# A change to a kernel

A Trainium2 kernel in raw Bass. Each change is traced through the code before it is run; then its result is given, and at the end why.

## The inputs

From the reference program:

~~~python
kernel_name = 'mk_macaron_d1_jaxref_r8_0da64a'
_drawn_inputs = setup_inputs
def setup_inputs(seed: int=0):
    np.random.seed(seed)
    _w = jnp.asarray
    def _L0_attn_setup():
        import jax, jax.numpy as jnp
        import numpy as np
        BATCH, SEQ, D_EMBED, N_HEADS, D_HEAD = (1, 256, 128, 16, 64)
        MASK_VAL = 10000000000.0
        key = jax.random.key(seed)
        ks = jax.random.split(key, 5)
        s = 1.0 / np.sqrt(D_EMBED).astype(np.float32)
        return {'x': jax.random.normal(ks[0], (BATCH, SEQ, D_EMBED), jnp.float32), 'W_Q': jax.random.normal(ks[1], (N_HEADS, D_HEAD, D_EMBED), jnp.float32) * s, 'W_K': jax.random.normal(ks[2], (N_HEADS, D_HEAD, D_EMBED), jnp.float32) * s, 'W_V': jax.random.normal(ks[3], (N_HEADS, D_HEAD, D_EMBED), jnp.float32) * s, 'W_O': jax.random.normal(ks[4], (N_HEADS, D_EMBED, D_HEAD), jnp.float32) * s}
    _L0_attn_in = _L0_attn_setup()
    def _L0_ffn_setup():
        import jax, jax.numpy as jnp
        import numpy as np
        NEG_INF = jnp.float32(-1000000000.0)
        def _router(x, Wr, br, top_k=2):
            logits = jnp.einsum('bsd,de->bse', x, Wr) + br
            _, top_idx = jax.lax.top_k(logits, top_k)
            num_experts = logits.shape[-1]
            mask = jnp.any(top_idx[..., None] == jnp.arange(num_experts), axis=-2)
            sparse_logits = jnp.where(mask, logits, NEG_INF)
            weights = jax.nn.softmax(sparse_logits, axis=-1)
            return (weights, top_idx, mask)
        key = jax.random.key(seed)
        ks = jax.random.split(key, 8)
        B, S, D, E, H = (4, 256, 128, 8, 512)
        sd = 1.0 / np.sqrt(D)
        sh = 1.0 / np.sqrt(H)
        x = jax.random.normal(ks[0], (B, S, D), dtype=jnp.float32)
        Wr = jax.random.normal(ks[1], (D, E), dtype=jnp.float32) * sd
        br = jnp.zeros((E,), dtype=jnp.float32)
        W1 = jax.random.normal(ks[2], (E, D, H), dtype=jnp.float32) * sd
        b1 = jnp.zeros((E, H), dtype=jnp.float32)
        W2 = jax.random.normal(ks[3], (E, H, D), dtype=jnp.float32) * sh
        b2 = jnp.zeros((E, D), dtype=jnp.float32)
        return {'x': x, 'Wr': Wr, 'br': br, 'W1': W1, 'b1': b1, 'W2': W2, 'b2': b2}
    _L0_ffn_in = _L0_ffn_setup()
    _d = {'L0_attn_x': _L0_attn_in['x'], 'L0_attn_W_Q': _L0_attn_in['W_Q'], 'L0_attn_W_K': _L0_attn_in['W_K'], 'L0_attn_W_V': _L0_attn_in['W_V'], 'L0_attn_W_O': _L0_attn_in['W_O'], 'L0_ffn_Wr': _L0_ffn_in['Wr'], 'L0_ffn_br': _L0_ffn_in['br'], 'L0_ffn_W1': _L0_ffn_in['W1'], 'L0_ffn_b1': _L0_ffn_in['b1'], 'L0_ffn_W2': _L0_ffn_in['W2'], 'L0_ffn_b2': _L0_ffn_in['b2']}
    _x0 = _d['L0_attn_x']
    _d['L0_attn_x'] = jax.random.normal(jax.random.fold_in(jax.random.key(seed), 1), (8, 512, 128), dtype=_x0.dtype)
    del _x0
    return _d
def setup_inputs(seed=0):
    import zlib
    import numpy as np
    out = dict(_drawn_inputs(seed))
    spreads = {'L0_ffn_br': (0.0, 0.1), 'L0_ffn_b1': (0.0, 0.1), 'L0_ffn_b2': (0.0, 0.1)}
    factors = {}
    for name, (base, spread) in spreads.items():
        noise = np.random.default_rng([zlib.crc32(name.encode()), seed]).standard_normal(out[name].shape)
        drawn = base * np.exp(spread * noise) if base else spread * noise
        out[name] = jnp.asarray(drawn.astype(out[name].dtype))
    for name, factor in factors.items():
        out[name] = (out[name] * factor).astype(out[name].dtype)
    return out
~~~

## The kernel

This version passes the check below. Parts that the changes do not touch are left out, as marked.

~~~python
import concourse.bass as bass
from concourse import mybir
from contextlib import ExitStack
def macaron_block_kernel(
    nc: bass.Bass,
    x: bass.AP,
    w_q: bass.AP,
    w_k: bass.AP,
    w_v: bass.AP,
    w_o: bass.AP,
    w_r: bass.AP,
    b_r: bass.AP,
# ... lines 13 to 17 left out
):
    fp32 = mybir.dt.float32
    fp32r = mybir.dt.float32r
    bf16 = mybir.dt.bfloat16
    i32 = mybir.dt.int32
    ALU = mybir.AluOpType
    ACT = mybir.ActivationFunctionType
    AX = mybir.AxisListType
    P = 128
    BATCH, SEQ, D = x.shape
    HEADS, DH, _ = w_q.shape
    TOKENS = BATCH * SEQ
    TILES = TOKENS // P
    QT = SEQ // P
    PAIRS = HEADS // 2
    STEPS = BATCH * PAIRS
    EXPERTS, _, HIDDEN = w_1.shape
    CHUNKS = HIDDEN // P
    TOP = 2
    SCALE = float(DH) ** -0.5
    EPS = 1e-5
    MASKED = -1e10
    R = 2
    TS = R * P
    ROW = D + 16
    TOK, BEST, GATE1, STEP = range(D, D + 4)
    EARLY = 8
    NTS = [0, (TOP * TOKENS + EXPERTS * (TS - 1)) // TS]
    def full_tiles(batches):
        return -(-(TOP * batches * SEQ - EXPERTS * (TS - 1)) // TS)
    def whole_by(batches):
        return -(-(TOP * batches * SEQ - EARLY * P - EXPERTS * (TS - 1)) // TS)
    SEEN = range(3, 7)
    ORDERED = whole_by(SEEN[-1])
    UNITS_LEFT = (TOP * TOKENS - EARLY * P + EXPERTS * (P - 1)) // P
    LATE_HALVES = EXPERTS + 1 if (UNITS_LEFT - EXPERTS) % 2 else EXPERTS
    LAST_FULL = (UNITS_LEFT - LATE_HALVES) // 2 - ORDERED
    FIRST_NEEDED = EXPERTS - 1
    LAST_KINDS = [1] * FIRST_NEEDED + [0] * FIRST_NEEDED + [1] * (LATE_HALVES - FIRST_NEEDED) + [0] * (LAST_FULL - FIRST_NEEDED)
    HALVES = [1] * EARLY + [0] * ORDERED + LAST_KINDS
    NTS[0] = len(HALVES)
    FIRST = [0, NTS[0]]
    RESULTS = [sum(P if h else TS for h in HALVES[:n]) for n in range(NTS[0] + 1)]
    assert TOP * 2 * SEQ - EXPERTS * (P - 1) > (EARLY - 1) * P and whole_by(SEEN[0]) > 0
    LANDED = {0: 2, EARLY: SEEN[0], **{EARLY + whole_by(b - 1): b for b in SEEN[1:]}, EARLY + ORDERED: BATCH}
    def half(f, n):
        return f == 0 and HALVES[n] == 1
    def halved(c):
        return c < NTS[0] and HALVES[c] == 1
    def side(f, n):
# ... lines 68 to 75 stand in the diff
    FIRST_DONE = TABLES[0][2][0] + 2 * FIRST_NEEDED
    assert SEQ == 2 * TS and FIRST_DONE < NTS[0]
    def done_after(b):
        return max(TABLES[1][-1][0] + EXPERTS, (TOP * (b + 1) * SEQ + EXPERTS * (TS - 1)) // TS)
    XRING, WRING, YRING = 3, 3, 16
    BEHIND = 5
    UNDERWAY = 8
    BLANK_AT = 9
    WHOLE_AT, LAST_AT, NORM_AT = 1, 9, NTS[0] - 2
    FETCH_AT, COMBINE_AT = 34, 35
    LAST_PUT_AT = 9
    ctx = ExitStack()
    with ctx:
        def sb(name, shape, dt=fp32):
            return ctx.enter_context(nc.sbuf_tensor(name, shape, dt))
        def sem(name):
            return ctx.enter_context(nc.semaphore(name))
        ident = sb("ident", [P, P])
        causal = sb("causal", [P, SEQ])
        before_bf = sb("before_bf", [P, P], bf16)
        ones_bf = sb("ones_bf", [P, P], bf16)
        ones = sb("ones", [P, P])
        wq_hi, wk_hi, wv_hi = (sb(f"w{n}_hi", [D, PAIRS * P], fp32r) for n in "qkv")
        wq_lo, wk_lo, wv_lo = (sb(f"w{n}_lo", [D, PAIRS * P], fp32r) for n in "qkv")
        wo_t = sb("wo_t", [P, PAIRS * D])
        w2_sb = sb("w2_sb", [P, EXPERTS * CHUNKS * D])
        b1_t = sb("b1_t", [P, EXPERTS * CHUNKS])
        b2_bc = sb("b2_bc", [P, EXPERTS, D])
        wr_sb = sb("wr_sb", [D, EXPERTS])
        br_bc = sb("br_bc", [P, EXPERTS])
        xg = [sb(f"xg{i}", [P, R * ROW]) for i in range(XRING)]
        w1_raw = [sb(f"w1_raw{i}", [D, HIDDEN]) for i in range(WRING)]
        xr1 = [sb(f"xr1_{i}", [P, QT, ROW])[:, :, :] for i in range(2)]
        xh = [sb(f"xh{i}", [D, P]) for i in range(2)]
        y_sb = [sb(f"y_sb{i}", [P, R, D]) for i in range(YRING)]
        class Lots:
            def __init__(self, name, columns):
                self.columns, self.used = columns, 0
                self.t = sb(name, [P, columns])
            def __call__(self, columns):
                self.used += columns
                assert self.used <= self.columns
                return self.t[:, self.used - columns:self.used]
        xs = sb("xs", [P, TILES, D])
        lot = Lots("arena", 11776)
        xr0 = lot(TILES * ROW).rearrange("p (t d) -> p t d", t=TILES)
        b2g = [[lot(R * D).rearrange("p (r d) -> p r d", r=R) for i in range(4)]]
        lot.used = 0
# ... lines 124 to 160 left out
        WIDE = max(len(batches) for _, batches in UNITS) * QT
# ... lines 162 to 251 left out
        psum = ctx.enter_context(nc.psum_tensor("psum", [P, 8, 512], fp32))
        bank = [psum[:, i, :] for i in range(8)]
        x_loaded = [sem(f"x_loaded{u}") for u in range(U1)]
# ... lines 255 to 265 left out
        chain = sem("chain")
# ... lines 267 to 270 left out
        logits_ps = sem("logits_ps")
# ... lines 272 to 282 left out
        early_ready, early_ps = sem("early_ready"), sem("early_ps")
# ... lines 284 to 324 left out
        max_ready = sem("max_ready")
        exp_done = sem("exp_done")
        inv_ready = sem("inv_ready")
        inv_stored = sem("inv_stored")
        inv_loaded = [sem(f"inv_loaded{i}") for i in range(2)]
        pt_ps = sem("pt_ps")
        pt_act = sem("pt_act")
        pt_dve = sem("pt_dve")
        z_ps = sem("z_ps")
        z_ready = sem("z_ready")
        o_ps = sem("o_ps")
        o_added = sem("o_added")
        def wait(engine, semaphore, value):
            if value > 0:
                engine.wait_ge(semaphore, value)
        S_USES, PT_USES, PT_ACT, PT_DVE, V_PAIRS = 3, 5, 3, 2, 4
        def number_of(engine, table, n, most_it_can_be):
            _, values = nc.values_load_multi_w_load_instructions(
                table[0:1, n:n + 1], engines=[engine], min_val=0, max_val=most_it_can_be,
                skip_runtime_bounds_check_because="the table holds rows of x_slots, and experts clamped to the last")
            return values[0]
        def expert(engine, f, n):
            return number_of(engine, e_i[f], n, EXPERTS - 1)
        def starts_table(f, n):
            return n in [n0 for n0, _, _ in TABLES[f]]
        def table_of(f, n):
            return [n0 <= n < n1 for n0, n1, _ in TABLES[f]].index(True)
        def tables(f, t):
            return f * len(TABLES[0]) + t + 1
        def stored(n):
            return 16 * (n // YRING + 1)
        def last_in_place(j, tiles):
            return [n for n in range(tiles) if n % YRING == j][-1]
        def batch_rows(rows, b):
            return rows[b * SEQ:(b + 1) * SEQ, :].rearrange("(t p) d -> p t d", p=P)
        def unit_tiles(u):
            batches = UNITS[u][1]
            return slice(batches[0] * QT, (batches[-1] + 1) * QT)
        def first_unit(g):
            return [g in batches for _, batches in UNITS[:U1]].index(True)
        def rows_of(u):
            f, batches = UNITS[u]
            return xr1[batches[0] % 2] if f else xr0[:, unit_tiles(u), :]
        SCATTERED = 16 * TOP * QT
        def pair_cols(i):
            return slice(i % PAIRS * P, (i % PAIRS + 1) * P)
        LONG, SHORT, SIDES = bank[0:2], bank[2:4], bank[4:6]
        RING_A, RING_B, RING_C, O_BANK = bank[4:8]
# ... lines 373 to 379 stand in the diff
        TAKEN = bank[4][:, 256:256 + EXPERTS]
        def score_tile(t, h):
            both = (SIDES, SIDES, SHORT, LONG)[t]
            col = 2 * P if t == 0 else 0
            return both[h][:, col:col + (t + 1) * P]
        def turned_bank(i, g):
            if i == STEPS - 1:
                return (RING_B, RING_A, RING_C, RING_B, RING_A)[g]
            return (RING_C, LONG[0], LONG[1], K_BANK if i == STEPS - 2 else Q_BANK, RING_C)[g]
        def four_turned(g):
            return probs_t[:, g * 4 * P:(g + 1) * 4 * P]
        def route_step(b):
            return 5 if b + 1 < BATCH else 4
        def counted(i):
            b, s = divmod(i, PAIRS)
            if s == 0 and b >= 2:
                return b - 2
            return BATCH - 2 if i == STEPS - 2 else None
        TURN_STEP, PUT_STEP, JOIN_STEP = 4, 4, 5
        KEY_STEP, ORDER_STEP, LIST_STEP = 2, 3, 5
        def prob_tile(i, h, t):
            return probs[i % 2][h][:, P_COL[t]:P_COL[t] + (t + 1) * P]
        block = ctx.enter_context(nc.Block())
        @block.sync
        def _(sp):
            def blank_rows(f, row):
                rows = x_slots[f][bass.ds(row, TS), :].rearrange("(p r) d -> p (r d)", r=R)
                return sp.dma_start(rows, blank[:, :])
            x_tiles = x_rows.rearrange("(t p) d -> p t d", p=P)
            for u in range(U1):
                sp.dma_start(xs[:, unit_tiles(u), :], x_tiles[:, unit_tiles(u), :]).then_inc(x_loaded[u], 16)
            sp.dma_start(wq_nat, w_q.rearrange("(j a) h e -> (a h) j e", a=2)).then_inc(w_loaded, 16)
            sp.dma_start(wk_nat, w_k.rearrange("(j a) h e -> (a h) j e", a=2)).then_inc(w_loaded, 16)
            sp.dma_start(wv_nat, w_v.rearrange("(j a) h e -> (a h) j e", a=2)).then_inc(w_loaded, 16)
            sp.dma_start(wo_nat, w_o.rearrange("a e h -> e a h")).then_inc(w_loaded, 16)
            sp.dma_start(b2_bc[:, :, :], b_2.rearrange("(o e) d -> o e d", o=1).broadcast_to([P, EXPERTS, D])).then_inc(w2_loaded, 16)
            sp.dma_start(w2_sb[:, :].rearrange("p (e d) -> p e d", d=D), w_2.rearrange("e (c p) d -> p (e c) d", p=P)).then_inc(w2_loaded, 16)
            sp.wait_ge(zeros_ready, 1)
            for f in range(2):
                blank_rows(f, SPARE).then_inc(blanked[f], 16)
            def blank_ends(f, first, experts):
                _, values = nc.values_load_multi_w_load_instructions(
                    end_i[f][0:1, first:first + experts], engines=[mybir.EngineType.SP], min_val=0, max_val=SPARE - TS,
                    skip_runtime_bounds_check_because="an expert's rows end a tile before its region's end at the latest")
                for row in values:
                    blank_rows(f, row).then_inc(blanked[f], 16)
            known = {}
            def know(f, n):
# ... lines 428 to 502 left out
        def _(pool):
# ... lines 504 to 556 left out
            def put(u, k, t, done):
                f = UNITS[u][0]
# ... lines 559 to 582 left out
            for u in range(U1):
                pool.wait_ge(routed, u + 1)
                for t in range(unit_tiles(u).stop - unit_tiles(u).start):
                    if t % QT == 0:
                        pool.wait_ge(xr_ready, UNITS[u][1][t // QT] + 1)
# ... lines 588 to 597 left out
            for i in range(STEPS):
# ... lines 599 to 612 left out
                if b >= 2 and first <= s < first + QT:
                    pool.wait_ge(routed, U1 + b - 1)
                    for k in range(TOP):
                        put(U1 + b - 2, k, s - first, x_put[b - 2])
            pool.wait_ge(routed, U1 + 7)
            for j in range(TOP * QT):
# ... lines 619 to 624 left out
                put(U1 + 6, j % TOP, j // TOP, x_put[6])
            for n in range(NTS[1]):
                put_results(n)
                if n == LAST_PUT_AT:
                    pool.wait_ge(routed, U1 + 8)
                for j in range(TOP * QT):
                    if n == LAST_PUT_AT + max(j // 2, j - 3):
                        put(U1 + 7, j % TOP, j // TOP, x_put[7])
        @block.scalar
        def _(act):
# ... lines 635 to 637 left out
            def normalise(g):
                for t in range(g * QT, (g + 1) * QT):
                    ins = act.activation(xr0[:, t, 0:D], xs[:, t, :], ACT.Identity, bias=shift[:, t:t + 1], scale=rstd[:, t:t + 1])
                ins.then_inc(xr_ready, 1)
# ... lines 642 to 645 left out
            def take_gates(u):
                act.wait_ge(delta_ready, u + 1)
                width = unit_tiles(u).stop - unit_tiles(u).start
                act.activation(e_delta[:, 0:width], delta[:, 0:width], ACT.Exp).then_inc(exp_delta, 1)
            def take_weights(n):
                act.wait_ge(wt_ps, n + 1)
                cols = slice(n % 2 * 512, (n % 2 + 1) * 512)
                dst = (wq_hi, wk_hi, wv_hi, wo_t)[n // 2]
                act.activation(dst[:, cols], WT_BANKS[n % 3], ACT.Copy, scale=SCALE if n < 2 else 1.0).then_inc(wt_hi_ready, 1)
            def prepare_bias():
                act.wait_ge(bias_ps, 1)
                act.activation(b1_t[:, :], bank[5][:, 0:EXPERTS * CHUNKS], ACT.Copy).then_inc(bias_ready, 1)
# ... lines 658 to 689 left out
            def experts(f):
                for n in range(f, NTS[f]):
# ... lines 692 to 702 left out
                    if f == 1 and n == 8:
                        take_gates(U1 + 7)
# ... lines 705 to 718 left out
                act.wait_ge(max_ready, S_USES * i + use + 1)
                for t in tiles:
                    for h in range(2):
                        ins = act.activation(prob_tile(i, h, t), prob_tile(i, h, t), ACT.Exp, scale=-1.0,
                                             bias=neg_max[i % 2][:, h, t:t + 1], accum_out=row_sum[i % 2][:, h, t:t + 1])
                ins.then_inc(exp_done, 1)
            def transposed(i):
                wait(act, z_ps, i)
                for g in (0, 2, 3):
                    act.wait_ge(pt_ps, PT_USES * i + g + 1)
                    act.activation(four_turned(g), turned_bank(i, g), ACT.Copy).then_inc(pt_act, 1)
            def attention():
                take_k(0)
                take_q(0)
                for c in range(QT - 1):
                    take_v(c, (RING_A, RING_B)[c % 2])
                for i in range(STEPS):
                    b, s = divmod(i, PAIRS)
                    if i == STEPS - 1:
                        act.wait_ge(s_ps, S_USES * (STEPS - 1))
                        high_w(1, 0)
                    if i > 0:
                        transposed(i - 1)
                    if i == STEPS - 1:
                        high_x(1, 0)
                    exps(i, 0, [3])
                    if i + 1 < STEPS:
                        take_k(i + 1)
                        take_q(i + 1)
                    exps(i, 1, [2])
                    if s == TURN_STEP and b + 1 < BATCH:
                        take_for_attention(b + 1, RING_A)
                    if s == route_step(b) and b > 0:
                        take_rows(BATCH + b - 1, RING_A)
                    if i + QT - 1 < STEPS:
                        take_v(i + QT - 1, RING_B)
                    if counted(i) is not None:
                        take_gates(U1 + counted(i))
                    exps(i, 2, [1, 0])
                relu(1, 0)
                transposed(STEPS - 1)
                high_w(1, 1)
                high_x(1, 1)
                high_w(1, 2)
            def normalise_unit(u):
                act.wait_ge(norm_ready, u + 1)
                for g in UNITS[u][1]:
                    normalise(g)
# ... lines 767 to 795 stand in the diff
            experts(1)
            for b in range(BATCH):
                act.wait_ge(combined, b + 1)
                act.dma_start(batch_rows(out_rows, b), xs[:, b * QT:(b + 1) * QT, :]).then_inc(out_stored, 16)
        @block.vector
        def _(dve):
            chained = [0]
            def mark(ins):
                chained[0] += 1
                ins.then_inc(chain, 1)
                return chained[0]
            def after(step):
                dve.wait_ge(chain, step)
            def link(ins):
                after(mark(ins))
            def go_on(work, steps=1):
                for n, _ in enumerate(work):
                    if n + 1 == steps:
                        return
            def finish(work):
                for _ in work:
                    pass
            def chain_of(first, then):
                yield from first
                yield from then
            def measure(tokens, col):
                for n in range(tokens.shape[1]):
                    ins = dve.bn_stats(bn[:, col + n, :], tokens[:, n, :])
                    if n + 1 == tokens.shape[1]:
                        step = mark(ins)
                    yield
                after(step)
            def moments(tiles):
                dve.tensor_tensor(mean[:, tiles], bn[:, tiles, 1], bn[:, tiles, 4], ALU.add)
                dve.tensor_tensor(half_var[:, tiles], bn[:, tiles, 2], bn[:, tiles, 5], ALU.add)
                step = mark(dve.tensor_tensor(ln_t[:, tiles], bn[:, tiles, 1], bn[:, tiles, 4], ALU.subtract))
                yield
                after(step)
                step = mark(dve.tensor_tensor(ln_t[:, tiles], ln_t[:, tiles], ln_t[:, tiles], ALU.mult))
                yield
                after(step)
                dve.tensor_scalar(mean[:, tiles], mean[:, tiles], 0.5, None, ALU.mult)
                step = mark(dve.tensor_scalar(half_var[:, tiles], half_var[:, tiles], -0.5 / D, -0.5 * EPS, ALU.mult, ALU.add))
                yield
                after(step)
                step = mark(dve.scalar_tensor_tensor(out=half_var[:, tiles], in0=ln_t[:, tiles], scalar=-0.125, in1=half_var[:, tiles],
                                                     op0=ALU.mult, op1=ALU.add))
                yield
                after(step)
# ... lines 845 to 866 left out
            def normalise(tokens, dst, col, ready):
                for n in range(tokens.shape[1]):
                    ins = dve.tensor_scalar(dst[:, n, 0:D], tokens[:, n, :], mean[:, col + n:col + n + 1],
                                            rstd[:, col + n:col + n + 1], ALU.subtract, ALU.mult)
                    if n % QT == QT - 1:
                        ins.then_inc(ready, 1)
                    yield
# ... lines 874 to 879 left out
            def take_logits(u, source):
                w = width(u)
                tiles = unit_tiles(u)
                dve.wait_ge(logits_ps, (UNITS[u][1][-1] + 1) + BATCH * UNITS[u][0])
                if UNITS[u][0] == 0:
                    step = mark(dve.tensor_tensor(raw[:, 0:w, :], source[:, tiles.start * EXPERTS:tiles.stop * EXPERTS].rearrange("p (t e) -> p t e", e=EXPERTS),
                                                  wide(rstd[:, tiles], u), ALU.mult))
                    after(step)
                    dve.tensor_tensor(logit[:, 0:w, :], raw[:, 0:w, :], per_expert(br_bc[:, :], u), ALU.add).then_inc(logits_taken, 1)
                else:
                    dve.tensor_tensor(logit[:, 0:w, :], source[:, 0:w * EXPERTS].rearrange("p (t e) -> p t e", e=EXPERTS),
                                      per_expert(br_bc[:, :], u), ALU.add).then_inc(logits_taken, 1)
# ... lines 892 to 935 left out
            def place_rows(u, source):
                f, batches = UNITS[u]
# ... lines 938 to 953 left out
                if f == 1 and u + 1 < len(UNITS):
# ... lines 955 to 1052 left out
            def early_halves():
# ... lines 1054 to 1303 left out
            def experts(f):
# ... lines 1305 to 1309 left out
                for n in range(f, NTS[f]):
# ... lines 1311 to 1322 left out
                    if f == 0 and n == WHOLE_AT:
                        finish(work)
                    if f == 0 and n == WHOLE_AT + 1:
                        finish(whole_ranks())
                    if f == 0 and n == WHOLE_AT + 3:
                        finish(write_first(1))
                        work = last_tiles()
                    if f == 0 and n == LAST_AT:
                        finish(work)
                    if f == 0 and n == LAST_AT + 1:
                        work = last_ranks()
                    if f == 0 and n == LAST_AT + 3:
                        finish(work)
                    if f == 0 and n == LAST_AT + 4:
                        finish(write_first(2))
                        work = find_all()
                    if f == 0 and n == NORM_AT:
                        finish(work)
                        work = first_norm()
                    if f == 1 and n == 2:
                        finish(order_tiles(1, AUX[:, P:]))
                    if f == 1 and n == 3:
                        finish(write_second(1, AUX[:, 2 * P:]))
                        finish(work)
                    if f == 1 and n == 6:
                        take_logits(U1 + 7, AUX)
                        work = choose(U1 + 7)
                    if f == 1 and n == 8:
                        finish(work)
                    if f == 1 and n == 9:
                        work = place_rows(U1 + 7, AUX)
                    if f == 1 and n == 10:
                        finish(work)
                        work = seek_tiles(2)
                    if f == 1 and n == 11:
                        finish(work)
                    if f == 1 and n == 12:
                        finish(compare_tiles(2, AUX))
                    if f == 1 and n == 13:
                        finish(order_tiles(2, AUX[:, P:]))
                    if f == 1 and n == 14:
                        finish(write_second(2, AUX[:, 2 * P:]))
# ... lines 1365 to 1382 left out
                finish(work)
# ... lines 1384 to 1422 left out
            def second_rows(b, col):
                if b >= 2:
                    dve.wait_ge(x_put[b - 2], SCATTERED)
                yield from normalise(batch_of(b), xr1[b % 2], col, xr_ready)
# ... lines 1427 to 1444 left out
            def norms(b):
# ... lines 1446 to 1448 left out
                if b + 1 < BATCH:
                    yield from normalise(batch_of(b + 1), xa[(b + 1) % 2], 0, xa_ready)
                if b > 0:
                    yield from second_rows(b - 1, QT)
            def first_norm():
# ... lines 1454 to 1461 left out
                yield from normalise(batch_of(0), xa[0], 0, xa_ready)
            def attention():
# ... lines 1464 to 1466 left out
                for i in range(STEPS):
# ... lines 1468 to 1484 left out
                    if i == STEPS - 2:
                        finish(work)
# ... lines 1487 to 1493 left out
                    if s == 0 and b > 0:
                        work = next_measures(b)
                        if b >= 2:
                            work = chain_of(place_rows(U1 + b - 2, RING_A), work)
                    if b > 0 and s == route_step(b) + 1:
                        finish(work)
                        take_logits(U1 + b - 1, RING_A)
                        work = choose(U1 + b - 1)
                    if b == BATCH - 1 and s == KEY_STEP:
                        finish(compare_tiles(0, RING_A))
                    if b == BATCH - 1 and s == ORDER_STEP:
                        finish(order_tiles(0, RING_A))
                    if b == BATCH - 1 and s == LIST_STEP:
                        finish(write_second(0, RING_A[:, P:]))
# ... lines 1508 to 1510 left out
                    if i == STEPS - 2:
                        work = place_rows(U1 + BATCH - 2, RING_A)
# ... lines 1513 to 1515 left out
                    if s == route_step(b) + 2 and b + 1 < BATCH:
                        finish(work)
                invert(STEPS - 1)
                transposed(STEPS - 1, 1)
                finish(work)
                transposed(STEPS - 1, 4)
                finish(seek_tiles(1))
# ... lines 1523 to 1526 left out
                finish(compare_tiles(1, AUX))
                take_row(1, 1)
                low_w(1, 2)
                add_out(BATCH - 1)
            def unit_moments(first, last):
                cols = slice(unit_tiles(first).start, unit_tiles(last).stop)
                yield from moments(cols)
                dve.scalar_tensor_tensor(out=shift[:, cols], in0=mean[:, cols], scalar=-1.0, in1=rstd[:, cols],
                                         op0=ALU.mult, op1=ALU.mult).then_inc(norm_ready, 1)
                yield
            def unit_measures(u):
                dve.wait_ge(x_loaded[u], 16)
                yield from measure(xs[:, unit_tiles(u), :], unit_tiles(u).start)
            def name_tiles():
                dve.tensor_scalar(its_expert[:, 0:1], number[:, :], EXPERTS - 1, None, ALU.bitwise_and)
                link(dve.tensor_scalar(its_expert[:, 1:2], number[:, :], 3, None, ALU.logical_shift_right))
                dve.tensor_copy(number_f[:, :], number[:, :])
                link(dve.tensor_copy(place_f[:, :], its_expert[:, :]))
                dve.tensor_scalar(own[:, :], own_row[:, :], place_f[:, 0:1], None, ALU.is_equal)
                dve.tensor_scalar(facts[:, 1:2], place_f[:, 0:1], -1.0, float(EXPERTS), ALU.mult, ALU.add)
                dve.tensor_scalar(begins[:, :], place_f[:, 0:1], float(REGION), None, ALU.mult)
                link(dve.tensor_scalar(place_f[:, 1:2], place_f[:, 1:2], float(TS), None, ALU.mult))
                dve.scalar_tensor_tensor(out=starts[:, :], in0=place_f[:, 1:2], scalar=0.5, in1=begins[:, :], op0=ALU.mult, op1=ALU.add)
                link(dve.tensor_tensor(begins[:, :], begins[:, :], place_f[:, 1:2], ALU.add))
                dve.tensor_scalar(facts[:, 0:1], begins[:, :], -float(SPARE), None, ALU.add)
                dve.tensor_scalar(place_facts[:, 0:1], starts[:, :], -float(SPARE), None, ALU.add)
                dve.tensor_copy(second[:, 1:2], facts[:, 1:2])
                link(dve.tensor_copy(place_facts[:, 1:2], facts[:, 1:2]))
            def side_by_side(*works):
                works = list(works)
                while works:
                    works = [work for work in works if next(work, works) is not works]
            def place_unit(u):
                yield from choose(u)
                yield from weigh(u)
                yield from place_rows(u, bank[4])
            def split_all():
                for n in range(6):
                    split_weights(n)
                    yield
            dve.wait_ge(numbered, 1)
            name_tiles()
            dve.wait_ge(wr_loaded, 16)
            dve.wait_ge(centre_ps, 1)
            dve.scalar_tensor_tensor(out=wr_centred[:, :], in0=AUX[:, 3 * P:3 * P + EXPERTS], scalar=-1.0 / D, in1=wr_sb[:, :],
                                     op0=ALU.mult, op1=ALU.add).then_inc(centred, 1)
            finish(unit_measures(0))
            finish(unit_moments(0, 0))
            dve.wait_ge(const_ready, 2)
# ... lines 1576 to 1591 stand in the diff
            attention()
            experts(1)
            for b in range(2, BATCH):
                finish(combine(b))
        @block.tensor
        def _(pe):
            def transpose_rows(g, rows, dst):
                if g >= BATCH:
                    pe.wait_ge(xr_ready, g + 1)
                for t in range(QT):
                    ins = pe.transpose(dst[:, t * P:(t + 1) * P], rows[:, t, 0:D], ident[:, :])
                ins.then_inc(xrt_ps, 1)
            def logits(g, dst, col, weights=wr_sb):
                pe.wait_ge(xt_taken, g + 1)
                for t in range(QT):
                    to = col + t * EXPERTS
                    ins = pe.matmul(dst[:, to:to + EXPERTS], xt[g % 2][:, t * P:(t + 1) * P], weights[:, :], start=True, stop=True)
                ins.then_inc(logits_ps, 1)
            def turn_tokens(g):
                pe.wait_ge(x_loaded[first_unit(g)], 16)
                wait(pe, xt_taken, g - 1)
                transpose_rows(g, xs[:, g * QT:(g + 1) * QT, :], bank[6 + g % 2])
            def first_logits(g):
                logits(g, LOGIT_BANKS[first_unit(g)], g * QT * EXPERTS, wr_centred)
            def count(u, dst):
                pe.wait_ge(counts_ready, u + 1)
                w = unit_tiles(u).stop - unit_tiles(u).start
                wide = w * EXPERTS
                pe.matmul(dst[:, 0:wide], before_bf[:, :], count_bf[:, 0:wide], start=True, stop=False)
                for t in range(1, w):
                    pe.matmul(dst[:, t * EXPERTS:wide], ones_bf[:, :], count_bf[:, 0:wide - t * EXPERTS],
                              start=False, stop=(t == w - 1))
                for b in range(w // QT):
                    for t in range((b + 1) * QT):
                        ins = pe.matmul(dst[:, wide + b * EXPERTS:wide + (b + 1) * EXPERTS], ones_bf[:, :], count_bf[:, t * EXPERTS:(t + 1) * EXPERTS],
                                        start=(t == 0), stop=(t == (b + 1) * QT - 1))
                ins.then_inc(places_ps, 1)
            def spread_keys(t, dst):
                pe.wait_ge(key_ready, t + 1)
                pe.matmul(dst[:, 0:P], ones[:, :], key_diag[:, :], start=True, stop=True).then_inc(keys_ps, 1)
            def order_tiles(t, dst):
                pe.wait_ge(there_ready, t + 1)
                pe.matmul(dst[:, 0:1], later_bf[:, :], ones_bf[:, 0:1], start=True, stop=True).then_inc(order_ps, 1)
            def list_tiles(t, dst):
                pe.wait_ge(hits_ready, t + 1)
                pe.matmul(dst[:, 8:8 + 3 * NTS[1]], ones[:, :], hits[:, :, :].rearrange("p i n -> p (i n)"), start=True, stop=True).then_inc(facts_ps, 1)
            def order_early():
                pe.wait_ge(early_ready, 1)
                pe.matmul(RANKS0[:, 0:1], before_bf[:, :], there_bf[:, :], start=True, stop=True).then_inc(early_ps, 1)
            def count_early():
                pe.wait_ge(chosen_ready, 1)
                pe.matmul(TAKEN, ones_bf[:, :], taken_bf[:, :], start=True, stop=True).then_inc(taken_ps, 1)
# ... lines 1644 to 1652 left out
            def list_first(t):
                n0, n1, _ = TABLES[0][t]
                w = n1 - n0
                pe.wait_ge(hits0_ready, t + 1)
                parts = 3 if t == 2 else 1
                for i in range(parts):
                    ins = pe.matmul(FACTS0[:, 0:2 * w].rearrange("p (i n) -> p i n", i=2), ones[:, :], hits0[:, i, :, 0:w],
                                    start=(i == 0), stop=(i == parts - 1))
                ins.then_inc(facts0_ps, 1)
            def prepare_bias():
                rows = EXPERTS * CHUNKS
                pe.transpose(bank[5][:, 0:rows], b1_nat, ident[0:rows, 0:rows]).then_inc(bias_ps, 1)
            def prepare_weights(n):
                pe.wait_ge(w_loaded, 64)
                wait(pe, wt_hi_ready, n - 2)
                wait(pe, wt_lo_ready, min(n - 2, 6))
                for a in range(4):
                    j = 4 * (n % 2) + a
                    rows = (wq_nat, wk_nat, wv_nat)[n // 2][:, j, :] if n < 6 else wo_nat[:, 2 * j:2 * j + 2, :].rearrange("e a h -> e (a h)")
                    ins = pe.transpose(WT_BANKS[n % 3][:, a * P:(a + 1) * P], rows, ident[:, :])
                ins.then_inc(wt_ps, 1)
# ... lines 1674 to 1732 left out
            def experts(f):
# ... lines 1734 to 1736 left out
                for n in range(f, NTS[f]):
# ... lines 1738 to 1751 left out
                    if f == 0 and n == WHOLE_AT + 2:
                        list_first(1)
                    if f == 0 and n == LAST_AT:
                        order_last()
                    if f == 0 and n == LAST_AT + 3:
                        list_first(2)
# ... lines 1758 to 1763 left out
                    if f == 1 and n == 4:
                        pe.wait_ge(tabled, tables(1, 1))
                        transpose_rows(15, rows_of(U1 + 7), AUX)
                    if f == 1 and n == 5:
                        logits(15, AUX, 0)
                    if f == 1 and n == 8:
                        pe.wait_ge(logits_taken, U1 + 8)
                        count(U1 + 7, AUX)
# ... lines 1772 to 1804 left out
            def ring_a_taken(i):
# ... lines 1806 to 1810 left out
                if b > 0 and s == route_step(b) + 1:
                    pe.wait_ge(logits_taken, U1 + b)
                if counted(i) is not None:
                    pe.wait_ge(places_taken, U1 + counted(i) + 1)
# ... lines 1815 to 1861 left out
            def attention():
# ... lines 1863 to 1868 left out
                for i in range(STEPS):
# ... lines 1870 to 1876 left out
                    scores(i, 1)
                    scores(i, 0).then_inc(s_ps, 1)
                    if i > 1:
                        project_out(i - 2)
                    if i > 0:
                        pe.wait_ge(exp_done, S_USES * i)
                        transposes(i - 1)
                    pe.wait_ge(max_ready, S_USES * i + 2)
                    if i + 1 < STEPS:
                        project_k(i + 1)
                    pe.wait_ge(max_ready, S_USES * (i + 1))
                    if i + QT - 1 < STEPS:
                        project_v(i + QT - 1, RING_B)
                    if i + 1 < STEPS:
                        wait(pe, pt_act, PT_ACT * i)
                        project_q(i + 1)
                    else:
                        transpose_x(1, 0)
                    if s == TURN_STEP and b + 1 < BATCH:
                        turn_for_attention(b + 1)
                    if b > 0 and s == route_step(b):
                        transpose_rows(BATCH + b - 1, rows_of(U1 + b - 1), RING_A)
                    if b == BATCH - 1 and s == LIST_STEP:
                        list_tiles(0, RING_A[:, P:])
                    if b > 0 and s == route_step(b) + 1:
                        logits(BATCH + b - 1, RING_A, 0)
                    if counted(i) is not None:
                        count(U1 + counted(i), RING_A)
                    if b == BATCH - 1 and s == KEY_STEP:
                        spread_keys(0, RING_A)
                    if b == BATCH - 1 and s == ORDER_STEP:
                        order_tiles(0, RING_A)
                    if i > 0:
                        attend(i - 1)
                pe.wait_ge(max_ready, S_USES * STEPS)
                up(1, 0)
                know(1, 0)
                pe.wait_ge(exp_done, S_USES * STEPS)
                transposes(STEPS - 1)
                project_out(STEPS - 2)
                spread_keys(1, AUX)
                know(1, 1)
                transpose_x(1, 1)
                attend(STEPS - 1)
            def place_unit(u):
                wait(pe, places_taken, u)
                count(u, bank[4])
            pe.wait_ge(ident_ready, 1)
# ... lines 1925 to 1958 stand in the diff
            pe.wait_ge(places_taken, U1)
            pe.wait_ge(wt_hi_ready, 8)
            pe.wait_ge(wt_lo_ready, 6)
            pe.wait_ge(bias_ready, 1)
            pe.wait_ge(w2_loaded, 32)
            experts(0)
            attention()
            experts(1)
_INS = ["L0_attn_x", "L0_attn_W_Q", "L0_attn_W_K", "L0_attn_W_V", "L0_attn_W_O", "L0_ffn_Wr", "L0_ffn_br",
        "L0_ffn_W1", "L0_ffn_b1", "L0_ffn_W2", "L0_ffn_b2"]
_OUTS = [((8, 512, 128), "float32")]
def kernel(**inputs):
    import numpy as _np
    import concourse.bacc as _bacc
    from concourse import mybir as _mybir
    from concourse.bass_utils import run_bass_kernel_spmd as _run
    nc = _bacc.Bacc("TRN2", target_bir_lowering=False, num_devices=1)
    arrays, args = {}, []
    for name in _INS:
        a = _np.ascontiguousarray(inputs[name])
        arrays[f"in_{name}_dram"] = a
        args.append(nc.dram_tensor(f"in_{name}_dram", a.shape, _mybir.dt.from_np(a.dtype), kind="ExternalInput").ap())
    for i, (shape, dtype) in enumerate(_OUTS):
        dt = _mybir.dt.from_np(_np.dtype(dtype))
        args.append(nc.dram_tensor(f"out_{i}_dram", shape, dt, kind="ExternalOutput").ap())
    macaron_block_kernel(nc, *args)
    r = _run(nc, [arrays], core_ids=[0])
    return r.results[0]["out_0_dram"]
~~~

## The check

Each version is built for the chip and then run in the instruction-level simulator with its race detector on. The run must end, and the outputs must be finite and agree with the reference within bounds. A version can fail by a data race, a semaphore race, a deadlock, NaN or inf, wrong values, a read of memory that it has not written, or a refusal by the build. The simulator fills memory that was never written with NaN and refuses most reads of bytes that still belong to an earlier tile.

## Change 1, to the kernel above

~~~diff
--- before.py
+++ after.py
@@ -68,8 +68,8 @@
         return (n + (1 - f) * (NTS[0] - 1)) % 2
     def splits(c):
         return sum(not half(0, n) for n in range(min(c, NTS[0]))) + max(0, c - NTS[0])
-    UNITS = [(0, range(0, 1)), (0, range(1, 3)), (0, range(3, 5)), (0, range(5, BATCH)), *((1, range(b, b + 1)) for b in range(BATCH))]
-    U1 = 4
+    UNITS = [(0, range(0, 2)), (0, range(2, 5)), (0, range(5, BATCH)), *((1, range(b, b + 1)) for b in range(BATCH))]
+    U1 = 3
     TABLES = [[(0, EARLY, range(0, 2)), (EARLY, EARLY + ORDERED, range(2, SEEN[-1])), (EARLY + ORDERED, NTS[0], range(SEEN[-1], BATCH))],
               [(0, full_tiles(6), range(0, 6)), (full_tiles(6), full_tiles(7), range(6, 7)), (full_tiles(7), NTS[1], range(7, BATCH))]]
     TURNS = [(EARLY + 1, TABLES[0][2][0]), ()]
@@ -373,7 +373,7 @@
         Q_BANK, K_BANK = bank[2:4]
         XT_BANK, AUX = bank[2], bank[3]
         WT_BANKS = [bank[0], bank[1], bank[2]]
-        LOGIT_BANKS = [bank[5], bank[5], bank[3], bank[5]]
+        LOGIT_BANKS = [bank[5], bank[3], bank[5]]
         H_BANKS = [(bank[0], bank[1]), (bank[4], bank[5])]
         Y_BANKS = [bank[6], bank[7]]
         RANKS0, FACTS0 = AUX[:, 0:64], AUX[:, 64:64 + 2 * LAST]
@@ -767,29 +767,27 @@
             def turned_rows(g):
                 take_rows(g, bank[6 + g % 2])
             turned_rows(0)
+            turned_rows(1)
             normalise_unit(0)
+            turned_rows(2)
             take_gates(0)
-            for g in range(1, 5):
+            for g in range(3, 5):
                 turned_rows(g)
             act.wait_ge(norm_ready, 2)
-            normalise(1)
+            normalise(2)
             turned_rows(5)
             take_gates(1)
-            normalise(2)
+            normalise(3)
+            normalise(4)
             turned_rows(6)
             turned_rows(7)
-            for n in range(6):
+            for n in range(8):
                 take_weights(n)
             act.wait_ge(norm_ready, 3)
-            normalise(3)
-            normalise(4)
-            take_gates(2)
-            for n in range(6, 8):
-                take_weights(n)
-            for g in UNITS[3][1]:
+            for g in UNITS[2][1]:
                 normalise(g)
             prepare_bias()
-            take_gates(3)
+            take_gates(2)
             high_x(0, 0)
             experts(0)
             attention()
@@ -1576,16 +1574,13 @@
             dve.wait_ge(router_w_loaded, 32)
             take_logits(0, LOGIT_BANKS[0])
             finish(place_unit(0))
-            finish(unit_measures(1))
+            side_by_side(early_halves(), unit_measures(1))
             side_by_side(unit_moments(1, 1), unit_measures(2))
             take_logits(1, LOGIT_BANKS[1])
             finish(place_unit(1))
-            side_by_side(early_halves(), unit_measures(3))
-            side_by_side(unit_moments(2, 3), split_all())
+            side_by_side(unit_moments(2, 2), split_all())
             take_logits(2, LOGIT_BANKS[2])
             finish(place_unit(2))
-            take_logits(3, LOGIT_BANKS[3])
-            finish(place_unit(3))
             dve.wait_ge(const_ready, 3)
             dve.wait_ge(w2_loaded, 32)
             experts(0)
@@ -1925,34 +1920,31 @@
             pe.wait_ge(wr_loaded, 16)
             pe.matmul(AUX[:, 3 * P:3 * P + EXPERTS], ones[:, :], wr_sb[:, :], start=True, stop=True).then_inc(centre_ps, 1)
             turn_tokens(0)
+            turn_tokens(1)
             pe.wait_ge(centred, 1)
             first_logits(0)
-            turn_tokens(1)
+            first_logits(1)
             turn_tokens(2)
             pe.wait_ge(const_ready, 2)
             place_unit(0)
-            first_logits(1)
             turn_tokens(3)
+            order_early()
             first_logits(2)
             turn_tokens(4)
+            list_first(0)
+            count_early()
             first_logits(3)
+            first_logits(4)
             turn_tokens(5)
+            turn_tokens(6)
             place_unit(1)
-            first_logits(4)
-            turn_tokens(6)
-            order_early()
             first_logits(5)
             turn_tokens(7)
-            list_first(0)
-            count_early()
             first_logits(6)
             first_logits(7)
-            for n in range(6):
+            for n in range(8):
                 prepare_weights(n)
             place_unit(2)
-            for n in range(6, 8):
-                prepare_weights(n)
-            place_unit(3)
             pe.wait_ge(logits_taken, U1)
             pe.wait_ge(router_w_loaded, 32)
             prepare_bias()
~~~

### Trace

1. Diff, hunk by hunk.
 - `UNITS`/`U1`: first-pass units become batches 0-1, 2-4, 5-7 (three instead of four). This shifts `x_loaded`, `routed`, `logits_taken` and `places_taken` counts.
 - `LOGIT_BANKS`: `[bank[5], bank[3], bank[5]]`, so unit 1 (batches 2-4) writes bank 3.
 - ACT prologue: order of `turned_rows`, `normalise`, `take_gates`, `take_weights` (`xt_taken`, `xr_ready`, `exp_delta`, `wt_hi_ready`).
 - DVE prologue: `early_halves()` moves from after unit 1 to after unit 0, beside `unit_measures(1)`; unit 3's calls go.
 - PE prologue: `order_early`, `list_first(0)`, `count_early` move up, in among `first_logits(2)` and `first_logits(3)`. All eight `prepare_weights` precede `place_unit(2)`.

2. Shapes. SEQ is 512, QT is 4, BATCH is 8 and EXPERTS is 8. Batch g has 32 logit columns, starting at `g * QT * EXPERTS` = 32g. `WIDE` was 3*4 = 12 and is still 12. The unit 1 count covers w = 12 tiles: 96 columns plus 3*8 = 24, 120 in all, well inside bank 4. The old unit 3 had the same size.

3. Is `early_halves` fed early enough? `TABLES[0][0]` is `(0, EARLY, range(0, 2))`, and new unit 0 is exactly batches 0 and 1. `finish(place_unit(0))` precedes it, so the counts for both batches exist. The body of `early_halves` is left out, but nothing printed asks it for batch 2.

4. Can ACT and PE lock?
 - PE turns 0 and 1, then waits `centred`. `first_logits(0)` and `first_logits(1)` need `xt_taken` 1 and 2, which ACT gives by `turned_rows(0)` and `turned_rows(1)` before any norm wait.
 - `turn_tokens(2)` waits `xt_taken` 1. ACT then runs `normalise_unit(0)` on `norm_ready` 1 from `unit_moments(0, 0)`, then `turned_rows(2)`, then `take_gates(0)`.
 - PE's `turn_tokens(5)` and `turn_tokens(6)` need `xt_taken` 4 and 5, given by `turned_rows(3)` and `turned_rows(4)` before ACT's wait for `norm_ready` 2.
 - `place_unit(1)` needs `choose(1)`, which needs logits up to batch 4; these come before it on PE. No cycle shows.

5. Tail. `norm_ready` gets increments from `unit_moments(0,0)`, `(1,1)` and `(2,2)`, three in all, and ACT waits for 3. `prepare_weights(7)` waits `wt_hi_ready` 5 and `wt_lo_ready` 5. DVE supplies the latter in `split_all`, before `take_logits(2)`. ACT runs `prepare_bias` before `take_gates(2)`; PE's `prepare_bias` waits only for `logits_taken` 3, after the count that `choose(2)` supplies. The internals of `choose` are left out; the printed order offers no cycle.

6. Bank 4. `count_early` writes `TAKEN` = bank 4 columns 256:264. PE has passed `order_early`, hence `early_ready`, which DVE raises after `place_unit(0)` finished reading bank 4. `count(1)` follows `choose(1)`, which DVE runs only after `early_halves` completes. Those reads are separated from the writes.

7. Bank 5. Unit 0's logits sit in columns 0:64. The next bank 5 write is `first_logits(5)`, after `place_unit(1)`, by which time `take_logits(0)` is past. `prepare_bias` writes bank 5 columns 0:32 after `logits_taken` 3. This separates it from the unit 2 read at 160:256, so there the code orders whole banks, even for disjoint columns.

8. Bank 3. Does the new unit 1 share it safely with the early tables? `RANKS0` is AUX 0:64 and `FACTS0` starts at column 64; AUX is bank 3. PE order is now `order_early()`, `first_logits(2)`, `turn_tokens(4)`, `list_first(0)`, `count_early()`, `first_logits(3)`. `order_early` writes `RANKS0[:, 0:1]` and increments `early_ps`, which tells DVE that column 0 may be read. PE goes straight to `first_logits(2)`, writing `LOGIT_BANKS[1]` = bank 3, columns 64:96, four matmuls over all partitions.

9. What holds that write back until DVE has read the rank? `logits` waits only for `xt_taken` g+1 = 3. ACT raises this in `turned_rows(2)`, which depends on `turn_tokens(2)`, issued before `place_unit(0)`, and on `norm_ready` 1. None of these depends on the DVE read after `early_ps`. The value 3 is normally reached before `order_early` even runs, so the matmuls follow at once while DVE wakes and reads the same bank and quadrants. The Trainium skill's page "PSUM — Partial Sum Buffer" says TensorE writing and VectorE reading one bank and quadrant together collide even on disjoint columns, with no arbitration. Before the change, PE's next work after `order_early` was `first_logits(5)` in bank 5 and a turn in bank 7, then `list_first(0)` behind `hits0_ready`. The finding is an unordered PE write against a DVE read in bank 3.

10. Byte overlap too? `list_first(0)` has w = 8 and writes `FACTS0[:, 0:16]`, which is bank 3 columns 64:80. `first_logits(2)` put batch 2's logits at 2*32 = 64 to 96. PE writes are in order, so the facts replace the logits of tiles 8 and 9. `take_logits(1, LOGIT_BANKS[1])` reads `tiles.start*EXPERTS` = 64 to 160, and runs only after `early_halves`, which supplies the hits that `list_first(0)` awaits. So two tiles are routed on table numbers instead of logits, on every schedule. Previously bank 3 held only batches 3 and 4, columns 96:160, clear of 64:80.

11. Second bank exposure: `first_logits(3)` writes bank 3 columns 96:128 after `list_first(0)`, while the facts are due to be read. Between them stands `count_early` on `chosen_ready`. Whether that increment follows the facts read is in left-out lines, so it is not relied on.

12. Weighing. Two faults stand. The overwritten logits are certain and would give finite wrong routing, visible only when outputs are compared. The bank 3 conflict from step 9 has no ordering wait on any printed path and occurs earlier, just after `order_early`, while the race detector is on. The forecast is a race report on bank 3 before any output comparison; wrong values are the alternative should the detector judge only by bytes.

Verdict before the run: it fails with a data race (chance of passing: 3 in 100).

### Result

The version failed with a data race.

~~~text
PsumBankConflict: PSUM bank conflict (core 0): DVE READ(psum) and the earlier PE WRITE(psum) both use PSUM bank 3, partitions 0-31, and nothing orders them: the earlier instruction is PE instruction #50 and engine DVE is only synchronized with PE instructions through #46.
Prior Instruction I-14350 :  PE Matmult out=[dt.float32@psum_set+1624:[[4096, 128], [1, 8]]] in=[dt.float32@wr_centred_set:[[8, 128], [1, 8]], dt.float32@xt0_set+384:[[512, 128], [1, 128]]] start_tensor_calc=True stop_tensor_calc=True tile_size=(128, 128) tile_position=(0, 0)  update:S[logits_ps]++1
Current Instruction I-8588 : DVE TensorCopy wait:S[early_ps]>=1 out=[dt.float32@rank_set:[[1, 128], [1, 1]]] in=[dt.float32@psum_set+1536:[[4096, 128], [1, 1]]]  update:S[chain]++1
~~~

## Trying a fix

Step 9 found it: the PE write at 1624 is bank 3 column 88, batch 2's last tile; the DVE read at 1536 is `RANKS0` column 0. Synchronization stops at #46, before #50. Moving unit 1 to bank 5 also cures step 10's overlap and step 11's exposure.

~~~diff
--- before.py
+++ after.py
@@ -374,5 +374,5 @@
         XT_BANK, AUX = bank[2], bank[3]
         WT_BANKS = [bank[0], bank[1], bank[2]]
-        LOGIT_BANKS = [bank[5], bank[3], bank[5]]
+        LOGIT_BANKS = [bank[5], bank[5], bank[5]]
         H_BANKS = [(bank[0], bank[1]), (bank[4], bank[5])]
         Y_BANKS = [bank[6], bank[7]]
~~~

Bank 3 then holds only the early tables. In bank 5 the units use columns 0:64, 64:160 and 160:256; `place_unit(0)` and `place_unit(1)` on PE wait for counts made after the preceding unit's logits are read, so reads and next writes are ordered. No semaphore count changes. The remaining risk is the earlier `early_halves`, whose left-out lines may use a bank or scratch tile shared with unit 1. Chance of passing: 77 in 100.

The patched version passed the check.

The run bears out the cause and shows no further race; the overlap at columns 64:80 was never tested alone, and the patched version was not run on a chip. The patch cures the fault and adds no wait, giving up only the change's bank 3 for unit 1. The forecast's "Bank 3 then holds only the early tables" is false: the centring product is at 384:392. A wait before `first_logits(2)` alone would leave step 10's overlap.

## Why change 1 failed

The deciding rule is one bank and quadrant, not shared bytes; it comes from the message and from the Trainium skill's page "PSUM — Partial Sum Buffer". That page gives a hardware error and mostly wrong read data for a TensorE write meeting a VectorE read, so on a chip the read can return wrong data when the two overlap (not run).

In the first kernel `first_logits(3)` and `first_logits(4)`, the logit writes in bank 3, were issued before `order_early`, so the read's wait for `early_ps` covered them too.

The trace in hindsight. The verdict before the run was right. Steps 8 and 9 decided it.

Step 10 says "Previously bank 3 held only batches 3 and 4, columns 96:160"; bank 3 also held the ranks at column 0, the facts from column 64 and the centring product. Its overlap stands on recount: the facts replace the logits of tiles 8 and 9. The failing run stopped before that second fault could show; the patched version lacks it, since its unit 1 logits lie in bank 5. Step 12's doubt whether the detector judges only by bytes is settled: columns 0 and 88:96 are disjoint and were reported.

Steps 3, 5, 6 and 11 rested partly on left-out bodies; in step 6 these are the lines of DVE that raise `early_ready` and read bank 4. Step 5 says that PE's `prepare_bias` "waits only for `logits_taken` 3"; PE also waits there for `router_w_loaded` 32, a wait that DVE has already passed before `take_logits(0, ...)`, so the conclusion stands.

To carry over. When regrouping work changes which PSUM bank a TensorE write uses or moves it earlier, list every VectorE or ScalarE access, read or write, of that bank in the quadrants written, whatever its columns, and find what orders the write before or after each one. Then check columns for overwritten results still unread.
